# A change to a kernel

A Trainium2 kernel in raw Bass. Each change is traced through the code before it is run; then its result is given, and at the end why.

## The inputs

The reference program's inputs, by name, type and shape:

~~~text
x: float32 [8, 256, 256]
ctx_1024: float32 [8, 256, 256]
mask_BxS2_ff1: float32 [8, 256]
g_xattn: float32 [2]
g_ffn: float32 [2]
L0_ffn_Wg: float32 [256, 16]
L0_ffn_bg: float32 [16]
L0_ffn_W1: float32 [16, 256, 1024]
L0_ffn_b1: float32 [16, 1024]
L0_ffn_W2: float32 [16, 1024, 256]
L0_ffn_b2: float32 [16, 256]
L1_xattn_wq: float32 [256, 256]
L1_xattn_wk: float32 [256, 256]
L1_xattn_wv: float32 [256, 256]
L1_xattn_ln_gamma: float32 [256]
L1_xattn_ln_beta: float32 [256]
L1_xattn_dense_w: float32 [256, 256]
L1_xattn_dense_b: float32 [256]
L1_ffn_rn_g: float32 [256]
L1_ffn_rn_b: float32 [256]
L1_ffn_router_w: float32 [8, 256]
L1_ffn_router_b: float32 [8]
L1_ffn_ln_g: float32 [8, 256]
L1_ffn_ln_b: float32 [8, 256]
L1_ffn_w1: float32 [8, 256, 1024]
L1_ffn_b1: float32 [8, 1024]
L1_ffn_w2: float32 [8, 1024, 256]
L1_ffn_b2: float32 [8, 256]
~~~

## The kernel

This version passes the check below. Parts that the changes do not touch are left out, as marked.

~~~python
from contextlib import ExitStack
import numpy as np
import concourse.bass as bass
from concourse import mybir
F32, BF16, I32 = mybir.dt.float32, mybir.dt.bfloat16, mybir.dt.int32
ACT = mybir.ActivationFunctionType
ALU = mybir.AluOpType
AX = mybir.AxisListType
P = 128
B, S, D = 8, 256, 256
NT = B * S // P
H, DH = 16, 16
# ... lines 13 to 42 left out
        if self.reg is None and self.c in SPLIT_AT:
# ... lines 44 to 46 left out
def wait(e, sem, value):
    if not isinstance(value, int):
        e.wait_ge(sem, value)
        if e.engine in TICKS:
            e.sem_inc(TICKS[e.engine], 1)
    elif value > 0:
        e.wait_ge(sem, value)
LOOP_FROM, LOOPS = 3, 2
GROUPS = ((0, 2), (2, 4), (4, 8), (8, 12), (12, 16))
# ... lines 56 to 72 left out
def attention(nc, top, a, K):
# ... lines 74 to 76 left out
    with ExitStack() as ctx:
# ... lines 78 to 124 left out
        def sync(e):
            def load(dst, src, i, s):
                t0, t1 = GROUPS[i]
                e.dma_start(dst[:, t0:t1, :], src.rearrange("b (c p) d -> p (b c) d", p=P)[:, t0:t1, :]).then_inc(s[i], 16)
# ... lines 129 to 156 left out
            def step(n):
# ... lines 158 to 168 left out
                elif n.reg is None and n.c == -1:
# ... lines 170 to 175 left out
                elif n.reg is None and n.c == 0:
                    read_heads(Unit(3))
                    load(ctx_sb, ctx_in, 4, s_cx)
                elif n.reg is None and n.c == 1:
# ... lines 180 to 317 left out
        def scalar(e):
# ... lines 319 to 379 left out
            def step(n):
# ... lines 381 to 392 left out
                elif not first:
# ... lines 394 to 415 left out
        def vector(e):
# ... lines 417 to 420 left out
            def statistics(g):
                t0, t1 = GROUPS[g]
                sl = slice(t0, t1)
                e.wait_ge(s_x[g], 16)
                for t in range(t0, t1):
                    e.bn_stats(stats[:, t, :], x_sb[:, t, :]).then_inc(s_dv, 1)
                e.wait_ge(s_dv, t0 + t1)
                for t in range(t0, t1):
                    e.bn_aggr(mv[:, t, :], stats[:, t, :]).then_inc(s_dv, 1)
                e.wait_ge(s_dv, 2 * t1)
# ... lines 431 to 461 left out
            def step(n):
# ... lines 463 to 477 left out
                elif n.reg is None and n.c == -1:
# ... lines 479 to 483 left out
                elif not (n.reg is None and n.c == 1):
# ... lines 485 to 540 left out
        def tensor(e):
# ... lines 542 to 573 left out
            def pass2(m, u):
# ... lines 575 to 580 left out
                for a in range(2):
                    h = 2 * u + a
                    for c in range(2):
# ... lines 584 to 586 left out
                        if u in SELECTED and m.selected():
                            continue
# ... lines 589 to 671 left out
PAIRS = 2 * TOK // P
LANE, LANES, MIXED = P // 4, 4, 3
SLOTS = PAIRS + MIXED
MIXED_AFTER = (12, 21, 29)
LANES_FROM = (4, 13, 22)
SEQ = [s for r in range(PAIRS) for s in [r] + [PAIRS + c for c, m in enumerate(MIXED_AFTER) if m == r]]
# ... lines 678 to 796 left out
def expert_tiles(nc, sem, pre, K, tiles, rows_dram, y_dram, table, func, cols, load, load_small, side, head, banks):
    w1, w2, s_w1, s_w2, ready = K["w1"], K["w2"], K["s_w1"], K["s_w2"], K["w_ready"]
    WR = len(s_w1)
    GR, YR = 8, 4
    AHEAD = GR - 2
    with ExitStack() as ctx:
# ... lines 803 to 819 left out
        with nc.Block(no_gpsimd_drain=True) as block:
            @block.sync
            def _(e):
# ... lines 823 to 828 left out
                def weights(n, second):
                    if ready <= n < tiles:
                        if second:
                            load(e, Unit(n), 1, w2[:, n % WR], s_w2[n % WR], lambda: wait(e, s_d, n - WR + 1))
                        else:
                            load(e, Unit(n), 0, w1[:, n % WR], s_w1[n % WR], lambda: wait(e, s_hp, 2 * (n - WR) + 2))
# ... lines 835 to 839 left out
                for n in range(tiles):
                    weights(n + (WR - 1), False)
                    weights(n + (WR - 2), True)
                    if n + 2 < tiles:
                        small(n + 2)
                    side.load_router(e, n - 4)
                e.wait_ge(s_h, 2 * tiles)
                for r in range(YR):
                    e.wait_ge(s_st[r], landed(tiles - 1 - (tiles - 1 - r) % YR, YR))
                side.load_rows(e)
            @block.tensor
            def _(e):
# ... lines 852 to 857 left out
                def up(n):
                    r = n % 2
                    wait(e, s_te, n + 1)
                    wait(e, s_w1[n % WR], landed(n, WR))
                    for j in range(NJ):
                        if j % 4 == 0:
                            wait(e, s_h, 2 * (n - 2) + j // 4 + 1)
                        for k in range(2):
                            i = e.matmul(HP[r][:, j, :], w1[:, n % WR, k, P * j:P * j + P], rT[:, r, k, :],
# ... lines 867 to 869 left out
                def down(n):
                    r = n % 2
                    wait(e, s_w2[n % WR], landed(n, WR))
                    wait(e, s_y, n - 1)
                    for j in range(NJ):
                        if j % 4 == 0:
                            wait(e, s_h, 2 * n + j // 4 + 1)
                        i = e.matmul(Y[r][:, 0:D], hT[:, r, j, :], w2[:, n % WR, j, :], start=(j == 0), stop=(j == NJ - 1))
                    i.then_inc(s_d, 1)
# ... lines 879 to 881 left out
                for n in range(tiles + 1):
                    if n < tiles:
# ... lines 884 to 886 left out
                    if n + 1 < tiles:
# ... lines 888 to 890 left out
                    if n >= 1:
                        down(n - 1)
                side.turn_router(e, states[4])
                side.tensor_tail(e, states)
                e.wait_ge(s_y, tiles - 1)
                keep_clock(e, Y[0][:], K, 4)
            @block.scalar
            def _(e):
                head.scalar(e)
                side.scalar_head(e, turned, product)
                for n in range(tiles):
# ... lines 902 to 914 left out
            def _(e):
# ... lines 916 to 930 left out
                for n in range(tiles + 1):
                    if n + 1 < tiles:
# ... lines 933 to 939 left out
            def _(e):
# ... lines 941 to 953 left out
                for n in range(tiles + 1):
                    if n + AHEAD < tiles:
# ... lines 956 to 959 left out
def mixed_tile(n):
    return SEQ[n] - PAIRS if SEQ[n] >= PAIRS else None
def entry_of(n):
    return n + sum(mixed_tile(m) is not None for m in range(n))
def last_entry(n):
    return entry_of(n) + (mixed_tile(n) is not None)
def top2_tiles(nc, sem, K, table, table2, cols, load, load_small, load_lane, load_lane_small, out, s_gt, head, banks):
    w1, w2, s_w1, s_w2, ready = K["w1"], K["w2"], K["s_w1"], K["s_w2"], K["w_ready"]
    l1, l2, s_l1, s_l2 = K["lane_up"], K["lane_down"], K["s_lane_up"], K["s_lane_down"]
    WR, tiles = len(s_w1), SLOTS
    GR, YR = 8, 4
    AHEAD = GR - 2
    with ExitStack() as ctx:
        sb = lambda n, s: ctx.enter_context(nc.sbuf_tensor("e1_" + n, s, F32))
        rows, hT = K["e1_rows"], K["e1_hidden"]
        rT = sb("rT", [P, 2, 2, P])
        col = sb("col", [P, 4, cols])
        lcol = sb("lcol", [P, LANES, 4])
        lb1, hid = K["lane_biases"], K["lane_hidden"]
        b2b = sb("b2b", [P, 4, D])
        gate = sb("gate", [P, 4, 1])
        yo = sb("yo", [P, YR, D])
        HP, Y, T = banks
        flatHP = [v[:].rearrange("p j t -> p (j t)") for v in HP]
        s_rw = [sem(f"e1_rw{i}") for i in range(GR)]
        s_in = [sem(f"e1_in{i}") for i in range(4)]
        s_b2 = [sem(f"e1_b2{i}") for i in range(4)]
        s_g = [sem(f"e1_g{i}") for i in range(4)]
        s_os = [sem(f"e1_os{i}") for i in range(YR)]
        s_t, s_te, s_hp, s_h, s_d, s_b, s_y, s_z, s_lc, s_lb, s_hb = (
            sem("e1_" + n) for n in ("t", "te", "hp", "h", "d", "b", "y", "z", "lc", "lb", "hb"))
        position = {s: n for n, s in enumerate(SEQ)}
        mixed_at = [position[PAIRS + c] for c in range(MIXED)]
        def landed(n, ring):
            return 16 * (n // ring + 1)
        def columns_landed(n):
            return 16 * sum(mixed_tile(m) is None for m in range(n % 4, n + 1, 4))
        def biases_landed(n):
            return 16 * sum(1 if mixed_tile(m) is None else LANES for m in range(n % 4, n + 1, 4))
        def stores_landed(n):
            return 16 * sum(1 if mixed_tile(m) is None else 2 for m in range(n % YR, n + 1, YR))
        def freed_up(e, r):
            if r >= WR:
                e.wait_ge(s_hp, 2 * entry_of(position[r - WR]) + 2)
        def freed_down(e, r):
            if r >= WR:
                e.wait_ge(s_d, position[r - WR] + 1)
        with nc.Block(no_gpsimd_drain=True) as block:
            @block.sync
            def _(e):
                def small(n):
                    r, c = n % 4, mixed_tile(n)
                    if n >= 4:
                        e.wait_ge(s_h, 2 * last_entry(n - 4) + 2)
                        e.wait_ge(s_te, n - 3)
                        e.wait_ge(s_b, n - 3)
                    if c is None:
                        load_small(e, Unit(SEQ[n]), col[:, r], s_in[r], b2b[:, r], s_b2[r])
                        return
                    if c >= 1:
                        e.wait_ge(s_te, mixed_at[c - 1] + 1)
                        e.wait_ge(s_hb, 2 * c)
                    for k in range(LANES):
                        lane = slice(LANE * k, LANE * k + LANE)
                        load_lane_small(e, c, k, lcol[:, k], s_lc, lb1[lane, :], s_lb, b2b[lane, r], s_b2[r])
                def weights(r, second):
                    if ready <= r < PAIRS:
                        if second:
                            load(e, Unit(r), 1, w2[:, r % WR], s_w2[r % WR], lambda: freed_down(e, r))
                        else:
                            load(e, Unit(r), 0, w1[:, r % WR], s_w1[r % WR], lambda: freed_up(e, r))
                def lane_weights(r):
                    for c in range(MIXED):
                        i = r - LANES_FROM[c]
                        if 0 <= i < 2 * LANES:
                            if c == 0 and i == 0:
                                K["lanes_known"](e)
                            k, second = i % LANES, i // LANES
                            if c >= 1 and second:
                                e.wait_ge(s_d, mixed_at[c - 1] + 1)
                            elif c >= 1:
                                e.wait_ge(s_hp, 2 * entry_of(mixed_at[c - 1]) + 2)
                            load_lane(e, c, k, second, (l2 if second else l1)[k], (s_l2 if second else s_l1)[k])
                head.sync(e)
                small(0)
                small(1)
                head.gates(e)
                load(e, Unit(1), 0, w1[:, 1], s_w1[1], lambda: e.wait_ge(s_rw[0], 16))
                load(e, Unit(1), 1, w2[:, 1], s_w2[1], lambda: None)
                e.wait_ge(K["s_kept"], 32 * (NT // GT))
# ... lines 1050 to 1056 stand in the diff
                        lane_weights(SEQ[n])
                for r in range(YR):
                    e.wait_ge(s_os[r], stores_landed(tiles - 1 - (tiles - 1 - r) % YR))
            @block.tensor
            def _(e):
                def turn_rows(n):
                    wait(e, s_rw[n % GR], landed(n, GR))
                    wait(e, s_te, n - 1)
                    for k in range(2):
                        i = e.transpose(T[n % 2][:, P * k:P * k + P], rows[:, n % GR, P * k:P * k + P], K["identf"][:])
                    i.then_inc(s_t, 1)
                def up(n):
                    r, s, i = n % 2, SEQ[n] % WR, entry_of(n)
                    wait(e, s_te, n + 1)
                    wait(e, s_w1[s], landed(SEQ[n], WR))
                    for j in range(NJ):
                        if j == 6 and n == 0:
                            turn_rows(1)
                        if j % 4 == 0:
                            wait(e, s_h, 2 * (i - 2) + j // 4 + 1)
                        for k in range(2):
                            m = e.matmul(HP[i % 2][:, j, :], w1[:, s, k, P * j:P * j + P], rT[:, r, k, :],
                                         start=(k == 0), stop=(k == 1))
                        if j % 4 == 3:
                            m.then_inc(s_hp, 1)
                def up_lanes(n):
                    r, c, i = n % 2, mixed_tile(n), entry_of(n)
                    wait(e, s_te, n + 1)
                    for k in range(LANES):
                        e.wait_ge(s_l1[k], 16 * (c + 1))
                    for b in range(2):
                        wait(e, s_h, 2 * (i - 2) + b + 1)
                        for k in range(2):
                            for l in range(LANES):
                                lane = slice(LANE * l, LANE * l + LANE)
                                m = e.matmul(flatHP[i % 2][lane, 512 * b:512 * b + 512], rT[:, r, k, lane],
                                             l1[l][:, k, 512 * b:512 * b + 512], start=(k == 0), stop=(k == 1),
                                             skip_group_check=True)
                        m.then_inc(s_hp, 1)
                def turn_hidden(n):
                    i = last_entry(n)
                    for j in range(NJ):
                        if j % 4 == 0:
                            wait(e, s_h, 2 * (i - 1) + j // 4 + 1)
                        m = e.transpose(HP[i % 2][:, j, :], hid[:, P * j:P * j + P], K["identf"][:])
                        if j % 4 == 3:
                            m.then_inc(s_hp, 1)
                def down(n):
                    r, s, i = n % 2, SEQ[n] % WR, entry_of(n)
                    wait(e, s_w2[s], landed(SEQ[n], WR))
                    wait(e, s_b, n - 1)
                    for j in range(NJ):
                        if j % 4 == 0:
                            wait(e, s_h, 2 * i + j // 4 + 1)
                        m = e.matmul(Y[r][:, 0:D], hT[:, r, j, :], w2[:, s, j, :], start=(j == 0), stop=(j == NJ - 1))
                    m.then_inc(s_d, 1)
                def down_lanes(n):
                    r, c, i = n % 2, mixed_tile(n), last_entry(n)
                    for k in range(LANES):
                        e.wait_ge(s_l2[k], 16 * (c + 1))
                    wait(e, s_b, n - 1)
                    for j in range(NJ):
                        if j % 4 == 0:
                            wait(e, s_h, 2 * i + j // 4 + 1)
                        for l in range(LANES):
                            lane = slice(LANE * l, LANE * l + LANE)
                            m = e.matmul(Y[r][lane, 0:D], hT[:, r, j, lane], l2[l][:, j, :], start=(j == 0), stop=(j == NJ - 1),
                                         skip_group_check=True)
# ... lines 1125 to 1143 stand in the diff
                    e.wait_ge(s_t, 1)
                    e.wait_ge(s_in[0], columns_landed(0))
                    for k in range(2):
                        m = e.activation(rT[:, 0, k, :], T[0][:, P * k:P * k + P], ACT.Identity, bias=col[:, 0, NJ + 2 + k:NJ + 3 + k],
                                         scale=col[:, 0, NJ + k:NJ + k + 1])
                    m.then_inc(s_te, 1)
                head.scalar(e)
                scale_first()
                for n in range(tiles):
                    r, i = n % 2, entry_of(n)
                    if mixed_tile(n) is None:
                        e.wait_ge(s_in[n % 4], columns_landed(n))
                        wait(e, s_d, n - 1)
                        for j in range(NJ):
                            if j % 4 == 0:
                                wait(e, s_hp, 2 * i + j // 4 + 1)
                            m = e.activation(hT[:, r, j, :], HP[i % 2][:, j, :], ACT.Gelu, bias=col[:, n % 4, j:j + 1])
                            if j % 4 == 3:
                                m.then_inc(s_h, 1)
                        continue
                    for b in range(2):
                        e.wait_ge(s_hb, 2 * mixed_tile(n) + b + 1)
                        e.activation(hid[:, 512 * b:512 * b + 512], hid[:, 512 * b:512 * b + 512], ACT.Gelu).then_inc(s_h, 1)
                    wait(e, s_d, n - 1)
                    for b in range(2):
                        e.wait_ge(s_hp, 2 * (i + 1) + b + 1)
                        e.activation(hT[:, r, 4 * b:4 * b + 4, :], HP[(i + 1) % 2][:, 4 * b:4 * b + 4, :], ACT.Copy).then_inc(s_h, 1)
            @block.vector
            def _(e):
                def evac(n):
                    r, c = n % 2, mixed_tile(n)
                    wait(e, s_t, n + 1)
                    if n >= 2:
                        e.wait_ge(s_hp, 2 * entry_of(n - 2) + 2)
                    if c is None:
                        e.wait_ge(s_in[n % 4], columns_landed(n))
                        for k in range(2):
                            m = e.tensor_scalar(rT[:, r, k, :], T[r][:, P * k:P * k + P], col[:, n % 4, NJ + k:NJ + k + 1],
                                                col[:, n % 4, NJ + 2 + k:NJ + 3 + k], ALU.mult, ALU.add)
                        m.then_inc(s_te, 1)
                        return
                    e.wait_ge(s_lc, 16 * LANES * (c + 1))
                    for k in range(2):
                        for l in range(LANES):
                            m = e.tensor_scalar(rT[:, r, k, LANE * l:LANE * l + LANE],
                                                T[r][:, P * k + LANE * l:P * k + LANE * l + LANE], lcol[:, l, k:k + 1],
                                                lcol[:, l, 2 + k:3 + k], ALU.mult, ALU.add)
                    m.then_inc(s_te, 1)
                def add_biases(n):
                    c, i = mixed_tile(n), entry_of(n)
                    e.wait_ge(s_lb, 16 * LANES * (c + 1))
                    if c >= 1:
                        e.wait_ge(s_hp, 2 * last_entry(mixed_at[c - 1]) + 2)
                    for b in range(2):
                        half = slice(512 * b, 512 * b + 512)
                        e.wait_ge(s_hp, 2 * i + b + 1)
                        e.tensor_tensor(hid[:, half], flatHP[i % 2][:, half], lb1[:, half], ALU.add).then_inc(s_hb, 1)
                def result(n):
                    r = n % YR
                    wait(e, s_d, n + 1)
                    e.wait_ge(s_b2[n % 4], biases_landed(n))
                    if n >= YR:
                        e.wait_ge(s_os[r], stores_landed(n - YR))
                    e.tensor_tensor(yo[:, r], Y[n % 2][:, 0:D], b2b[:, n % 4], ALU.add).then_inc(s_b, 1)
                    e.wait_ge(s_g[n % 4], landed(n, 4))
                    e.wait_ge(s_b, n + 1)
                    e.tensor_scalar(yo[:, r], yo[:, r], gate[:, n % 4, 0:1], None, ALU.mult).then_inc(s_y, 1)
                e.memset(gate[:], 0.0).then_inc(s_z, 1)
                head.vector(e)
                evac(1)
                for n in range(tiles + 1):
                    if 1 <= n < tiles - 1:
                        evac(n + 1)
                    if n < tiles and mixed_tile(n) is not None:
                        add_biases(n)
                    if n >= 1:
                        result(n - 1)
            @block.gpsimd
            def _(e):
                outs = out.rearrange("b s d -> (b s) d")
                by = lambda n, i: bass.IndirectOffsetOnAxis(ap=table[:, SEQ[n], i:i + 1], axis=0)
# ... lines 1225 to 1234 left out
                def add_rows(n):
# ... lines 1236 to 1238 left out
                    if mixed_tile(n) is None:
# ... lines 1240 to 1243 left out
                    add_to(second(mixed_tile(n)), n)
# ... lines 1245 to 1258 left out
                for n in range(tiles + 1):
                    if n + AHEAD < tiles:
                        fetch(n + AHEAD)
                    if n + 2 < tiles:
# ... lines 1263 to 1318 left out
def switch_layer(nc, sem, a, K, before):
    gates, route = K["gates"], K["route"]
    with ExitStack() as ctx:
# ... lines 1322 to 1328 left out
        with ExitStack() as c2:
            sb2 = lambda n, s, d: c2.enter_context(nc.sbuf_tensor("b_" + n, s, d))
# ... lines 1331 to 1338 left out
            t1 = sb2("t1", [P, 8, NT], F32)
# ... lines 1340 to 1434 left out
            def route_vector(e):
# ... lines 1436 to 1439 left out
                mx, wm, pos, keep, sl, g, se = (t1[:, i, :] for i in range(7))
# ... lines 1441 to 1477 left out
class KeysValues:
# ... lines 1479 to 1509 left out
    def load_rows(self, e):
        for (t0, t1), s in zip(Y0_GROUPS, self.s_y0):
            e.dma_start(self.y0[:, t0:t1, :], self.K["y0"].rearrange("(t p) d -> p t d", p=P)[:, t0:t1, :]).then_inc(s, 16)
# ... lines 1513 to 1614 left out
    def turn(self, e, t, turned, arrived=None):
        e.wait_ge(self.s_ke, t)
        if arrived is not None:
            for i, (t0, t1) in enumerate(GROUPS):
                if t0 <= t < t1:
# ... lines 1620 to 1666 left out
    def tensor_free(self, e, tiles):
        e.wait_ge(self.s_ke, tiles)
        e.wait_ge(self.s_kr, tiles)
# ... lines 1670 to 1748 left out
def linear_attention(nc, sem, a, K, out, states):
# ... lines 1750 to 1752 left out
    with ExitStack() as ctx:
# ... lines 1754 to 1818 left out
        def pool(e):
# ... lines 1820 to 1838 left out
            def shift_logits(t0, t1):
                e.wait_ge(s_we, 3)
                e.wait_ge(s_ap, t1)
                e.tensor_tensor(xw[:, t0:t1, :], xw[:, t0:t1, :], bwr[:].unsqueeze(1).to_broadcast([P, t1 - t0, E1]), ALU.add
# ... lines 1843 to 1851 left out
            def scaled(t):
# ... lines 1853 to 1856 left out
                e.wait_ge(s_bw, 1 + sum(t >= t1 for t0, t1 in SHIFTED))
# ... lines 1858 to 1868 left out
            for i in range(END):
# ... lines 1870 to 1875 left out
                for (t0, t1), at in zip(SHIFTED, SHIFT_AT):
                    if i == at:
                        shift_logits(t0, t1)
# ... lines 1879 to 1975 left out
        def scalar(e):
            def gated(t):
                for (t0, t1), s in zip(Y0_GROUPS, s_y0):
# ... lines 1979 to 2135 left out
def top2_layer(nc, sem, a, K, out, before):
    x_sb, gates = K["x"], K["gates"]
    par, lg = K["top"]["par"], K["top"]["lg"]
    with ExitStack() as ctx:
# ... lines 2140 to 2187 left out
        K["s_lane_up"], K["s_lane_down"] = ([sem(f"d_lane_{n}{i}") for i in range(LANES)] for n in ("up", "down"))
        K["w1"], K["w2"] = K["w1"][:, 2:4], K["w2"][:, 2:4]
        K["s_w1"], K["s_w2"] = ([sem(f"d_{n}{i}") for i in range(2)] for n in ("up", "down"))
        with ExitStack() as c2:
            sb2 = lambda n, s, d=F32: c2.enter_context(nc.sbuf_tensor("d_" + n, s, d))
# ... lines 2193 to 2198 left out
            t1 = sb2("t1", [P, 12, NT])
# ... lines 2200 to 2216 left out
            spos = sb2("spos", [P, 2, NT], BF16)
            ohp = [v.rearrange("p (g q t) -> p g q t", g=NT // PG, t=PG) for v in marks]
            rhs = [sb2(f"rhs{i}", [P, NT, 3, SLOTS], BF16) for i in range(2)]
            soon = [sb2(f"soon{i}", [P, NT, 3, SOON], BF16) for i in range(2)]
            lfs, lis = sb2("lfs", [P, SOON]), sb2("lis", [P, SOON], I32)
            lf = sb2("lf", [P, 2, SLOTS])
            li = sb2("li", [P, SLOTS], I32)
            banks = tile_banks(nc, c2, "e1_")
            HP, (L, G), _ = banks
            C, F = (v[:, 0:4, :].rearrange("p a b -> p (a b)") for v in HP)
            Cv = C[:, 0:NT * E1].rearrange("p (t e) -> p t e", e=E1)
            s_cn, s_ex, s_r2, s_io = (sem("d_" + n) for n in ("cn", "ex", "r2", "io"))
            s_tab, s_oh, s_by = sem("d_tab"), sem("d_oh"), sem("d_by")
            N_IO = 15
            AT_BOTH, AT_DIFF, AT_BASE, AT_GATES = 13, 14, 29, 2
            def route_sync(e):
                before.sync(e)
                e.wait_ge(s_et, 1)
                load(e, Unit(0), 0, K["w1"][:, 0], K["s_w1"][0], lambda: None)
                load(e, Unit(0), 1, K["w2"][:, 0], K["s_w2"][0], lambda: None)
            def route_gates(e):
                e.wait_ge(s_gc, 2)
                e.dma_start(K["gate2"].rearrange("(o p) d -> o (p d)", p=P), gT[:]).then_inc(s_gt, 16)
            def route_pool(e):
                e.iota(K["top"]["iw"][:], pattern=[[-1, E1]], base=E1, channel_multiplier=0,
                       allow_small_or_imprecise_dtypes=True).then_inc(s_io, 1)
                before.pool(e)
                for dst, value in ((t8[:, 3, :], 1.0), (es[:, 1, 0:2], 1.0), (ls[:, 1, 0:LANES], 1.0),
                                   (nine[:, E1:E1 + 1], -2.0 * TOK)):
                    e.memset(dst, value).then_inc(s_io, 1)
                for dst, pattern, base, mul in ((over[:], [[LANE, 4]], 0, 0), (e8[:], [[-1, E1]], E1, 0),
                                                (sf[:], [[P, HALF], [P * HALF, 2], [0, E1 - 1]], 0, 0),
                                                (slots[:, 0:PAIRS], [[1, HALF], [HALF, 2]], 0, 0),
                                                (slots[:, PAIRS:SLOTS], [[1, MIXED]], PAIRS, 0),
                                                (lf1[:], [[1, NL], [0, E1 - 1]], 2 * TOK // LANE, 0),
                                                (part[:], [[0, NT]], 0, 1), (ttile[0][:], [[1, NT]], 0, 0), (ttile[1][:], [[1, NT]], NT, 0),
                                                (place[:], [[1, P], [0, PG]], 0, 0)):
                    e.iota(dst, pattern=pattern, base=base, channel_multiplier=mul,
                           allow_small_or_imprecise_dtypes=True).then_inc(s_io, 1)
                sh = [P, NT, E1]
                e.wait_ge(s_r2, AT_BASE)
                e.wait_ge(s_by, 1)
                e.tensor_tensor(cb[:], cs[:], t8[:, 2, :].unsqueeze(1).to_broadcast(sh), ALU.add).then_inc(s_by, 1)
                for k in range(2):
                    e.wait_ge(s_rs, k + 1)
                    list_scaled(e, soon[k], None, ttile[k][:], s_ss[1])
                e.wait_ge(K["s_kept"], 32 * (NT // GT))
                e.wait_ge(s_st, 1)
            def listed(e):
                e.wait_ge(s_tab, 1)
            def stored(e):
                e.wait_ge(s_tab, 4)
            def route_tensor(e):
                before.tensor(e)
                keep_clock(e, C, K, 14)
                e.wait_ge(s_r2, AT_BOTH)
                e.matmul(G[:, 256:256 + E1], K["onesb"][:], asum[:], start=True, stop=True).then_inc(s_cn, 1)
                prefix_counts(e, Cv, both, E1, K["tri"], K["onesb"]).then_inc(s_cn, 1)
                keep_clock(e, F, K, 36)
                for k in range(2):
                    for q in range(2):
                        e.wait_ge(s_ss[q], k + 1)
                    i = list_eight(e, F[:, 0:3 * SOON], ohp[k], soon[k], k == 0, k == 1, s_oh, NT // PG * k, lambda: None)
                i.then_inc(s_cn, 1)
                keep_clock(e, C, K, 4)
                for k in range(2):
                    for q in range(2):
                        e.wait_ge(s_sd[q], k + 1)
                    i = list_eight(e, L[:, 256:256 + 3 * SLOTS], ohp[k], rhs[k], k == 0, k == 1, s_oh, NT // PG * k, lambda: None)
                i.then_inc(s_cn, 1)
                e.wait_ge(s_od, AT_GATES)
                e.transpose(G[0:2 * NT, 0:P], gcat[:].rearrange("p o t -> p (o t)"), K["identf"][:]).then_inc(s_gc, 1)
                keep_clock(e, F, K, 2)
            def route_scalar(e):
                before.scalar(e)
                e.wait_ge(s_r2, AT_DIFF)
                e.activation(t1[:, 4, :], t1[:, 3, :], ACT.Exp).then_inc(s_ex, 1)
                e.wait_ge(s_cn, 2)
                e.activation(cs[:], Cv, ACT.Copy).then_inc(s_by, 1)
                e.wait_ge(s_io, N_IO)
# ... lines 2297 to 2302 stand in the diff
                e.wait_ge(s_gc, 1)
                e.activation(gT[:], G[0:2 * NT, 0:P], ACT.Copy).then_inc(s_gc, 1)
            def route_vector(e):
                before.vector(e)
                e.wait_ge(s_io, 1)
                c = Chain(e, s_r2)
                m1, m2, wm, dif, ed, pp = (t1[:, i, :] for i in range(6))
                tf, endt, base, one8, rest, q, key, rank, full, lq, lend, lbase, delta = (t8[:, i, :] for i in range(13))
                whole = nine[:, 0:E1]
                sh = [P, NT, E1]
                first_max(c, e, lg[:], E1, m1, w[:], wm, oh[0], iw)
                c(e.scalar_tensor_tensor(lg[:], oh[0], -3.0e38, lg[:], ALU.mult, ALU.add))
                first_max(c, e, lg[:], E1, m2, w[:], wm, oh[1], iw)
                c(e.tensor_tensor(both[:], oh[0], oh[1], ALU.add))
                with nc.allow_low_precision("counts of at most 16"):
                    c(e.tensor_reduce(asum[:], both[:].rearrange("p t e -> p e t"), axis=AX.X, op=ALU.add))
                assert c.count == AT_BOTH
                c(e.tensor_tensor(dif, m2, m1, ALU.subtract))
                assert c.count == AT_DIFF
                o = Chain(e, s_od)
                e.wait_ge(s_cn, 1)
                e.wait_ge(s_io, N_IO)
                sh8 = [P, E1, E1]
                c(e.tensor_copy(i8[:, 0, :], G[:, 256:256 + E1]))
                c(e.tensor_scalar(i8[:, 1, :], i8[:, 0, :], -P, None, ALU.bitwise_and))
                c(e.tensor_copy(whole, i8[:, 1, :]))
                c(e.tensor_reduce(left[:], nine[:], axis=AX.X, op=ALU.add, negate=True))
                c(e.tensor_tensor(rest, G[:, 256:256 + E1], whole, ALU.subtract))
                c(e.tensor_tensor(q4[:], rest.unsqueeze(2).to_broadcast([P, E1, 4]), over[:].unsqueeze(1).to_broadcast([P, E1, 4]),
                                  ALU.is_gt))
                c(e.tensor_reduce(q, q4[:], axis=AX.X, op=ALU.add))
                c(e.scalar_tensor_tensor(key, q, float(2 * E1), e8[:], ALU.mult, ALU.add))
                c(e.tensor_tensor(beat[:], key.unsqueeze(1).to_broadcast(sh8), key.unsqueeze(2).to_broadcast(sh8), ALU.is_gt))
                c(e.tensor_reduce(rank, beat[:], axis=AX.X, op=ALU.add))
                c(e.tensor_scalar(full, rank, float(P), left[:], ALU.mult, ALU.is_lt))
                c(e.scalar_tensor_tensor(tf, full, float(P), whole, ALU.mult, ALU.add))
                c(e.tensor_tensor_scan(endt, one8, tf, 0.0, ALU.mult, ALU.add))
                c(e.tensor_tensor(base, endt, tf, ALU.subtract))
                e.wait_ge(s_by, 1)
                c(e.tensor_tensor(beyond[:], cs[:], tf.unsqueeze(1).to_broadcast(sh), ALU.is_ge))
                assert c.count == AT_BASE
                c(e.tensor_tensor(sg[:], sf[:], endt[:, 0:E1 - 1].unsqueeze(1).to_broadcast([P, PAIRS, E1 - 1]),
                                  ALU.is_ge))
                c(e.tensor_reduce(es[:, 0, :], sg[:], axis=AX.X, op=ALU.add))
                c(e.tensor_tensor(es[:, 1, 2:PAIRS], es[:, 0, 2:PAIRS], es[:, 0, 0:PAIRS - 2], ALU.not_equal))
                e.tensor_copy(etab[:], es[:]).then_inc(s_et, 1)
                c(e.scalar_tensor_tensor(lq, full, 0.0, q, ALU.is_equal, ALU.mult))
                c(e.tensor_tensor_scan(lend, one8, lq, float(2 * TOK // LANE), ALU.mult, ALU.add))
                c(e.tensor_tensor(lbase, lend, lq, ALU.subtract))
                c(e.scalar_tensor_tensor(delta, lbase, float(LANE), endt, ALU.mult, ALU.subtract))
                e.wait_ge(s_by, 2)
                c(e.tensor_tensor(beyond[:], beyond[:], delta.unsqueeze(1).to_broadcast(sh), ALU.mult))
                c(e.tensor_tensor(cb[:], cb[:], beyond[:], ALU.add))
                sh2 = [P, NT, SLOTS]
                c(e.tensor_tensor(w2[:], ohs[:], cb[:].unsqueeze(1).to_broadcast([P, 2, NT, E1]), ALU.mult))
                c(e.tensor_reduce(s1[:], w2[:], axis=AX.X, op=ALU.add))
                c(e.tensor_copy(si[:], s1[:]))
                c(e.tensor_scalar(sj[:], si[:], 7, None, ALU.logical_shift_right))
                c(e.tensor_copy(stl[:], sj[:]))
                c(e.scalar_tensor_tensor(spos[:], stl[:], -float(P), s1[:], ALU.mult, ALU.add))
                def places(dst, n, k, s):
                    shape = [P, NT, n]
                    e.tensor_tensor(dst[:, :, 0, :], stl[:, k, :].unsqueeze(2).to_broadcast(shape),
                                    slots[:, 0:n].unsqueeze(1).to_broadcast(shape), ALU.is_equal).then_inc(s, 1)
                def tile_column(k):
                    e.wait_ge(s_rt, k + 1)
                    list_scaled(e, rhs[k], None, ttile[k][:], s_sd[1])
                for k in range(2):
                    places(soon[k], SOON, k, s_rs)
                for k in range(2):
                    mark_eight(e, ohp[k], spos[:, k, :], place[:], s_oh)
                places(rhs[0], SLOTS, 0, s_rt)
                e.wait_ge(s_cn, 3)
                list_tokens(c, e, table[:, 0:SOON, 0], F[:, 0:3 * SOON], SOON, lfs[:], lis[:], s_st)
                tile_column(0)
                places(rhs[1], SLOTS, 1, s_rt)
                tile_column(1)
                e.wait_ge(s_ex, 1)
                c(e.tensor_scalar(pp, ed, 1.0, None, ALU.add))
                c(e.reciprocal(pp, pp))
# ... lines 2383 to 2399 left out
def expert_weights(nc, sem, pre, K, tiles):
    ctx = ExitStack()
    K["w1"] = ctx.enter_context(nc.sbuf_tensor(pre + "up", [P, tiles, 2, FF], F32))
    K["w2"] = ctx.enter_context(nc.sbuf_tensor(pre + "down", [P, tiles, NJ, D], F32))
    K["s_w1"] = [sem(f"{pre}up{i}") for i in range(tiles)]
    K["s_w2"] = [sem(f"{pre}down{i}") for i in range(tiles)]
# ... lines 2406 to 2478 left out
~~~

## The check

Each version is built for the chip and then run in the instruction-level simulator with its race detector on. The run must end, and the outputs must be finite and agree with the reference within bounds. A version can fail by a data race, a semaphore race, a deadlock, NaN or inf, wrong values, a read of memory that it has not written, or a refusal by the build. The simulator fills memory that was never written with NaN and refuses most reads of bytes that still belong to an earlier tile.

## Change 1, to the kernel above

~~~diff
--- before.py
+++ after.py
@@ -1050,7 +1050,7 @@
                 for n in range(tiles):
                     if mixed_tile(n) is None:
                         weights(SEQ[n] + (WR - 1), False)
-                        weights(SEQ[n] + (WR - 2), True)
+                        weights(SEQ[n] + (WR - 1), True)
                     if n + 2 < tiles:
                         small(n + 2)
                     if mixed_tile(n) is None:
@@ -1125,19 +1125,25 @@
                     m.then_inc(s_d, 1)
                 head.tensor(e)
                 turn_rows(0)
-                for n in range(tiles + 1):
-                    if n < tiles and mixed_tile(n) is None:
+                for n in range(tiles):
+                    if mixed_tile(n) is None:
                         up(n)
-                    elif n < tiles:
+                    else:
                         up_lanes(n)
                     if n + 2 < tiles:
                         turn_rows(n + 2)
-                    if n >= 1 and mixed_tile(n - 1) is None:
+                    if mixed_tile(n) is not None:
                         down(n - 1)
-                    elif n >= 1:
+                        turn_hidden(n)
+                        continue
+                    if n == 0:
+                        continue
+                    if n == 1:
+                        down(0)
+                    elif mixed_tile(n - 1) is not None:
                         down_lanes(n - 1)
-                    if n < tiles and mixed_tile(n) is not None:
-                        turn_hidden(n)
+                    if n + 1 == tiles or mixed_tile(n + 1) is None:
+                        down(n)
             @block.scalar
             def _(e):
                 def scale_first():
@@ -2297,6 +2303,7 @@
                 for k in range(2):
                     e.wait_ge(s_rs, k + 1)
                     list_scaled(e, soon[k], part, None, s_ss[0])
+                e.activation(t1[:, 11, 0:1], t1[:, 4, 0:1], ACT.Gelu)
                 for k in range(2):
                     e.wait_ge(s_rt, k + 1)
                     list_scaled(e, rhs[k], part, None, s_sd[0])
~~~

### Trace

1. The diff, in order.
- Sync loop of `top2_tiles`: the second load call takes `SEQ[n] + (WR - 1)` instead of `SEQ[n] + (WR - 2)`. It touches `w2[:, r % WR]`, `s_w2[r % WR]` and the wait on `s_d`.
- Tensor loop: `range(tiles)` instead of `range(tiles + 1)`. A plain `down(n)` moves into trip n, except for n = 0 and for a tile before a mixed one, `down_lanes(n - 1)` stays in the trip after its tile, and `turn_hidden(n)` still follows `down(n - 1)`. It touches `Y`, `hT`, `s_d`, `s_b`, `s_h`, `s_hp`.
- `route_scalar`: a new `Gelu` from `t1[:, 4, 0:1]` into `t1[:, 11, 0:1]`, with no increment.

2. Numbers. 2048 tokens give PAIRS = 32 and SLOTS = 35. `MIXED_AFTER = (12, 21, 29)` gives SEQ = 0..12, 32, 13..21, 33, 22..29, 34, 30, 31. The mixed positions are 13, 23, 32. `K["s_w1"]` has two semaphores, so WR = 2. `entry_of` is n up to 13, 15 at 14, 26 at 24, and 36 and 37 at 33 and 34.

3. Is every weight loaded exactly once? `ready` is set in an unprinted line. Unit 0 is loaded in `route_sync` and unit 1 before the loop. The unchanged up call uses `SEQ[n] + 1`, which must supply r = 2 without repeating r = 1, so `ready` is 2. The new down call makes r = 1..32 over the plain tiles, and `ready <= r < PAIRS` keeps 2..31, each once. Complete.

4. Does any down get lost or reordered in the tensor loop?
- n=0: `up(0)`, `turn_rows(2)`, continue.
- n=1: `up(1)`, `turn_rows(3)`, `down(0)`, then `down(1)` since tile 2 is plain.
- n=2: `up(2)`, `turn_rows(4)`, `down(2)`.
- n=12: `up(12)`, `turn_rows(14)`; tile 13 is mixed, so no down.
- n=13: `up_lanes(13)`, `turn_rows(15)`, `down(12)`, `turn_hidden(13)`.
- n=14: `up(14)`, `turn_rows(16)`, `down_lanes(13)`, `down(14)`.
- n=31 skips its down; n=32 does `up_lanes`, `down(31)`, `turn_hidden`; n=33 does `up(33)`, `down_lanes(32)`, `down(33)`.
- n=34: `n + 1 == tiles` is tested first, so `mixed_tile(35)` is never evaluated, and `down(34)` runs.
The `s_d` increments come in tile order 0..34, so every reader of `s_d >= k + 1` keeps its meaning.

5. Can `down(n)` in trip n wait on something behind itself? It needs `s_h >= 2i + 1` and +2, which the scalar gelu of tile n gives. That gelu waits for `s_d >= n - 1`, or downs 0..n-2, all queued earlier, and for `s_hp` from `up(n)`. `down(n)` also needs `s_b >= n - 1`, which is `result(n - 2)` in vector trip n-1. That vector trip first runs `evac(n)`, needing `turn_rows(n)` from tensor trip n-2 and `s_hp` of tile n-2. Then `result(n - 2)` needs `s_d >= n - 1`. All are earlier, so no cycle here.

6. The mixed trip by hand, n=13. `down(12)` needs `s_b >= 11`, from `result(10)`. `turn_hidden(13)` has i = 14 and waits `s_h >= 27` and 28: the two gelus on `hid`, which need `s_hb` 1 and 2 from `add_biases(13)`. Vector trip 13 does `evac(14)` before it, needing `s_t >= 15` (queued in tensor trip 12) and `s_hp >= 26`. These are met. Trip 14: `up(14)` has i = 15 and waits `s_h >= 27`, then 28. `down_lanes(13)` waits `s_h >= 29`, 30, from the Copy activations behind `s_hp >= 29`, 30, given by `turn_hidden(13)`. `down(14)` waits `s_b >= 13`: `result(12)` in vector trip 13, needing `s_d >= 13`. Met by `down(12)`. Then `s_h >= 31` needs gelu 14, which asks `s_d >= 13` and `s_hp >= 31`. Both precede.

7. Does the sync queue now block too early? Trip n plain loads down r and waits `s_d >= position[r - 2] + 1` before `small(n + 2)`.
- n=1: r=2 waits `s_d >= 1`, so `down(0)`, in tensor trip 1. Before it stand `up(1)` and `turn_rows(3)`. `evac(1)` uses `small(1)`, done before the loop; no vector trip is needed.
- n=12: r=13 waits `s_d >= 12`, `down(11)` in tensor trip 11, whose weights came at sync trip 10.
- n=14: r=14 has position[12] = 12, so `s_d >= 13`, `down(12)` in tensor trip 13. The column data of tile 15 was issued at sync trip 13.
- n=33: r=31 has position[29] = 31, so `s_d >= 32`, `down(31)` in tensor trip 32.
In general the wait is for `down(n - 1)`, which needs `small(n - 1)` and w2 of tile n-1, issued in earlier sync trips. The lane loads behind it: c=1 first half at r=13..16 waits `s_hp >= 28`, second half at r=17 waits `s_d >= 14`; c=2 starts at r=22, n=24, after `up_lanes(23)`. Both precede the use at 23 and 32. No cycle.
The pool body is left out in part; its fetch for tile n+2 belongs to pool trip n-4, well behind the downs it could follow.

8. Data hazards of the earlier work. `Y[n % 2]` is rewritten only after `s_b >= n - 1`, hence after the vector read of tile n-2. `hT[:, r]` is rewritten only after `s_d >= n - 1`. `HP[i % 2]` is protected by `s_h` at `2 * (i - 2)`. `w2[:, r % 2]` is written after the matmul-attached `s_d` of tile position[r-2]; mixed tiles use `l2`, not `w2`. What of routing data in the Y banks, since `(L, G)` are those banks and `down(1)` comes sooner? The scalar's last read of `G` precedes gelu 1 on its queue, and `down(1)` waits `s_h >= 3`. The vector's reads of `L` and `G` precede `evac(1)`, which `up(1)` waits for. PSUM banks stay apart in time.

9. The new Gelu. SBUF fp32 [P, 1] in and out on ScalarE is legal, and row 11 is inside `[P, 12, NT]`. Who writes `t1[:, 4, :]`? The same queue's Exp, with `s_ex`, on which the scalar never waits. The Trainium skill on VectorE warns that a same-engine read after write is unsafe without a semaphore, giving a ScalarE case. Is there an indirect order? The later `cs` activation increments `s_by`; the page on PSUM states that ScalarE's queue is strict FIFO, and this kernel's grouped activations also increment only on the last. The vector does `e.wait_ge(s_by, 1)` before `beyond`, and its `places(soon[k], ...)` increments `s_rs` afterwards. The scalar waits `s_rs` to 2 before Gelu. The second `s_by` increment, from pool, itself waits for the first. So the chain Exp, `cs`, `s_by`, vector, `s_rs`, Gelu is present, given in-order completion on ScalarE.

10. Does another engine touch these bytes? The vector reads `ed`, row 4; read against read in SBUF is harmless. `pp` is row 5. The printed unpacking takes rows 0..5. Lines 2383 to 2399 are left out and could use row 11; nothing printed does. The Gelu input is the exponential of a difference of maxima, second minus first, so at most 1 and finite.

11. Weighing. The wait graph has no cycle in the first, mixed and last trips, every load and down occurs once, and the reused buffers keep their waits. The riskiest access is the Gelu read of row 4, closed by `e.wait_ge(s_by, 1)` on the vector followed by the `s_rs` wait. The residue is an unseen use of row 11, or a detector asking for a direct wait, both of which would be a data race. The forecast is a pass.

Verdict before the run: it passes the check (chance of passing: 85 in 100).

### Result

The version passed the check. It also gave the right result on a Trainium2 chip.

## Why change 1 passed

A near version failed with a data race:

~~~text
PsumBankConflict: PSUM bank conflict (core 0): PE WRITE(e1_Y0) and the earlier DVE READ(e1_Y0) both use PSUM bank 7, partitions 0-31, and nothing orders them: the earlier instruction is DVE instruction #961 and engine PE is only synchronized with DVE instructions through #960.
Prior Instruction I-13305 : DVE TensorScalarPtr out=[dt.float32@d_lf_set+35:[[70, 128], [1, 35]]] in=[dt.float32@e1_Y0_set+256:[[512, 128], [1, 35]], -65536, dt.float32@d_lf_set:[[70, 128], [1, 35]]] op0=AluOpType.mult reverse0=False op1=AluOpType.add reverse1=False apply_transpose=False is_tensor_scalar_addr=False is_scalar_tensor_tensor=True is_tensor_tensor_scan=False negate_second_output=False  update:S[d_r2]++1
[cut]
~~~

From that version to this one:

~~~diff
--- before.py
+++ after.py
@@ -1137,5 +1137,9 @@
                         turn_hidden(n)
                         continue
-                    if n >= 1 and mixed_tile(n - 1) is not None:
+                    if n == 0:
+                        continue
+                    if n == 1:
+                        down(0)
+                    elif mixed_tile(n - 1) is not None:
                         down_lanes(n - 1)
                     if n + 1 == tiles or mixed_tile(n + 1) is None:
~~~

The easiest place to break is the first write of Y[0]. During routing, `(L, G)` are the Y tiles, and the vector still reads `L` through list work. `down(0)` writes `Y[0][:, 0:D]`, while the DVE read covers 35 columns from column 256. The bytes differ but the bank is the same.

The near version has no `n == 1` branch. With tile 1 plain, its `down(n)` runs in trip 0, after `up(0)` and `turn_rows(2)`. `wait(e, s_b, n - 1)` is empty there, and `s_h` 1 and 2 come from scalar gelus. No wait orders PE after DVE #961, the read of `e1_Y0`; PE is synchronized only through #960. The PE instruction is cut from the message; it is likely the first matmul of `down(0)`.

Here trip 0 ends in `continue`, and trip 1 runs `up(1)` first. Its `wait(e, s_te, n + 1)` needs 2: one from `scale_first`, one from `evac(1)`, which stands after `head.vector(e)` on the vector queue. `down(0)` follows. The kernel before the change had the same order.

The deciding rule, from the message and the skill page on PSUM, is that two engines must be ordered per bank and 32-partition quadrant, even at disjoint columns.

The trace in hindsight. The forecast was right. Step 8 decided it: "The vector's reads of `L` and `G` precede `evac(1)`, which `up(1)` waits for." It names `down(1)` as the early write, though `L` is the bank of `down(0)`, which the same wait covers.

Step 7 is false in "In general the wait is for `down(n - 1)`": at n=14 it is `s_d >= 13`, so `down(12)`, and at n=33 `down(31)`, both n - 2.

`ready` as 2 in step 3, the pool queue in step 7 and row 11 in step 10 rested on left-out lines. The pass settles the doubts about row 11 and a demanded direct wait for the checker.

To carry over. When a software-pipelined PE loop is reordered, check the first trip for a write to a PSUM bank that setup code still reads, and find the wait that orders it after that read, even where the columns are disjoint.
